# A change to a kernel

A Trainium2 kernel in raw Bass. Each change is traced through the code before it is run; then its result is given, and at the end why.

## The inputs

From the reference program:

~~~python
kernel_name = 'mk_gnn_preln_d4_gnn_r8_c2b613'
~~~

The reference program's inputs, by name, type and shape:

~~~text
x: float32 [1250, 512]
src: int32 [20000]
dst: int32 [20000]
edge_type_2: int32 [20000]
edge_weight: float32 [20000]
node_vec: float32 [1250]
L0_gnn_basis1: float32 [30, 512, 512]
L0_gnn_att1: float32 [2, 30]
L0_gnn_gate_w1: float32 [2, 512, 1]
L0_gnn_root1: float32 [512, 512]
L0_gnn_bias1: float32 [512]
L0_gnn_basis2: float32 [30, 512, 512]
L0_gnn_att2: float32 [2, 30]
L0_gnn_gate_w2: float32 [2, 512, 1]
L0_gnn_root2: float32 [512, 512]
L0_gnn_bias2: float32 [512]
L1_gnn_W0_1: float32 [512, 512]
L1_gnn_W1_1: float32 [512, 512]
L1_gnn_b1: float32 [512]
L1_gnn_W0_2: float32 [512, 512]
L1_gnn_W1_2: float32 [512, 512]
L1_gnn_b2: float32 [512]
L2_gnn_Ws_self: float32 [3, 512, 512]
L2_gnn_Ws_neigh: float32 [3, 512, 512]
L2_gnn_bs: float32 [3, 512]
L3_gnn_W: float32 [4, 512, 128]
L3_gnn_a: float32 [4, 256]
~~~

## The kernel

This version passes the check below. Parts that the changes do not touch are left out, as marked.

~~~python
from contextlib import ExitStack
import numpy as np
import concourse.bass as bass
from concourse import mybir
F32 = mybir.dt.float32
F32R = mybir.dt.float32r
BF16 = mybir.dt.bfloat16
I32 = mybir.dt.int32
U8 = mybir.dt.uint8
ALU = mybir.AluOpType
ACT = mybir.ActivationFunctionType
AX = mybir.AxisListType
NODES, H, EDGES, HEADS, LAT = 1250, 512, 20000, 4, 128
P = 125
NT = NODES // P
# ... lines 16 to 21 left out
PAIRS = BUCKETS // 2
PW = 2 * P
# ... lines 24 to 34 left out
RGCN0, RGCN1, CONV0, CONV1, SAGE0, SAGE1, SAGE2, GAT = range(8)
LAYERS = [RGCN0, RGCN1, CONV0, CONV1, SAGE0, SAGE1, SAGE2]
def is_rgcn(l):
    return l in (RGCN0, RGCN1)
def is_conv(l):
    return l in (CONV0, CONV1)
def is_sage(l):
    return l in (SAGE0, SAGE1, SAGE2)
# ... lines 43 to 49 left out
    return NT * sum(rels(m) for m in range(l) if not is_conv(m))
def rest_tiles_before(l):
    return NT * sum(not is_conv(m) for m in range(l))
def rest_before(l):
    return NT * sum(rels(m) for m in range(l) if not is_conv(m))
def loads_before(l):
# ... lines 56 to 63 stand in the diff
def build(nc, a, out):
    ctx = ExitStack()
    with ctx:
        def sb(name, shape, dt=F32):
            return ctx.enter_context(nc.sbuf_tensor(name, shape, dt))
        def sem(name):
            return ctx.enter_context(nc.semaphore(name))
# ... lines 71 to 73 left out
        weight_d = scratch("adj_weight", [P, PAIRS, PW], F32)
        count_d = scratch("adj_count", [P, PAIRS, PW], BF16)
        sum_d = scratch("adj_sum", [P, NT, NODES], BF16)
        count_rest_d = scratch("count_rest", [P, PAIRS, PW], F32)
        typed_rest_d = scratch("typed_rest", [P, 2, PAIRS, PW], F32)
        total_d = scratch("count_total", [P, PAIRS, PW], F32)
        x_d = scratch("x_resid", [3, NODES, H], F32)
        hin_d = scratch("conv_in", [NODES, H], F32)
        rows_d = scratch("gat_rows", [2, 8, NODES], F32)
        Z_AT, T_AT, SELF_AT, WTS_AT, WORK_AT, SUM_AT, RING_AT, HT_AT, BIAS_AT, END = (
            0, 20480, 26736, 31856, 38000, 41072, 45168, 50168, 51168, 52192)
        arena_at = -(-nc.sbuf_base // 32) * 32
        arena = sb("arena", [128, END])
# ... lines 87 to 101 left out
        w2 = arena[:, SUM_AT:SUM_AT + 2 * KT * H].rearrange("p (r k f) -> p r k f", r=2, k=KT)
        rest_slab = nc.alloc_sbuf_tensor_at("rest_slab", [P, NODES], F32, offset=arena_at + 4 * (WTS_AT + KT * H))
# ... lines 104 to 127 left out
        first_x = arena[:, SUM_AT:SUM_AT + NT * H].rearrange("p (t f) -> p t f", t=NT)
# ... lines 129 to 143 left out
        raw_w = arena[0:P, RING_AT + 1280:RING_AT + 1760].rearrange("p (s c) -> p s c", s=3)
        rel_node = arena[0:P, RING_AT + 1760:RING_AT + 2080].rearrange("p (v c) -> p v c", v=2)
        tile_base = arena[0:P, RING_AT + 2080:RING_AT + 2080 + NT]
        onehots = arena[:, RING_AT + 2096:RING_AT + 2864].bitcast(BF16).rearrange("p (n v c) -> p n v c", n=2, v=6)
        raw_rows = arena[0:P, RING_AT + 2864:RING_AT + 2864 + 5 * PW].rearrange("p (v n c) -> p v n c", v=5, n=2)
        raw_count = arena[0:P, RING_AT + 4114:RING_AT + 4239].bitcast(BF16).rearrange("p (n c) -> p n c", n=2)
# ... lines 150 to 156 stand in the diff
        total = arena[0:P, 6256:12506].bitcast(BF16).rearrange("p (k n) -> p k n", k=NT)
        hh = arena[:, 12512:12512 + NT * HEADS * (LAT + 1)].rearrange("p (t h f) -> p t h f", t=NT, h=HEADS)
        ad_rows = arena[:, 17672:22672].rearrange("p (h c) -> p h c", h=HEADS)
        neg_t = arena[:, 22672:25172].rearrange("p (n c) -> p n c", n=2)
        max_t = arena[0:P, 25172:26422].rearrange("p (k c) -> p k c", k=NT)
        hT_gat = arena[:, RING_AT:RING_AT + NT * KT * P].rearrange("p (t k c) -> p t k c", t=NT, k=KT)
        total_row = arena[0:P, RING_AT:RING_AT + NODES]
        attn_t = arena[:, RING_AT + 1250:RING_AT + 3750].rearrange("p (n c) -> p n c", n=2)
        pos_t = arena[:, SUM_AT:SUM_AT + 3 * NODES].rearrange("p (n c) -> p n c", n=3)
        prod = arena[:, SUM_AT:SUM_AT + 2 * H].rearrange("p (n f) -> p n f", n=2)
        head_rows = wts_flat[:, 0:4 * NODES].rearrange("p (n v c) -> p n v c", n=2, v=2)
        top_rows = wts_flat[0:2 * NT, 4 * NODES:4 * NODES + 2 * P].rearrange("p (n c) -> p n c", n=2)
        score_rows = wts_flat[0:8, KT * H:KT * H + NODES]
        neg_vec = work_flat[0:P, 0:NODES]
# ... lines 171 to 176 left out
        top = small[:, 336:336 + 4 * NT].rearrange("p (h t) -> p h t", h=HEADS)
        score2 = small[:, 512:512 + 8 * NT].rearrange("p (h v t) -> p h v t", h=HEADS, v=2)
# ... lines 179 to 196 left out
        ps = ctx.enter_context(nc.psum_tensor("ps", [128, 8, 512], F32))
        const_ready = sem("const_ready")
        pool_step = sem("pool_step")
        dve_step = sem("dve_step")
# ... lines 201 to 205 left out
        rec_ready = sem("rec_ready")
# ... lines 207 to 239 left out
        first_x_in = sem("first_x_in")
# ... lines 241 to 261 left out
        agg_mm = sem("agg_mm")
# ... lines 263 to 265 left out
        nodes_hot = sem("nodes_hot")
        hot_ready = sem("hot_ready")
        hot_used = sem("hot_used")
        pair_act = sem("pair_act")
        stage_out = [sem(f"stage_out{n}") for n in range(3)]
# ... lines 271 to 277 stand in the diff
        score_mm = sem("score_mm")
        score_row = sem("score_row")
        top_ready = sem("top_ready")
        top_transposed = sem("top_transposed")
        top_row = sem("top_row")
# ... lines 283 to 285 left out
        mask_in = sem("mask_in")
        total_ready = sem("total_ready")
        x3_in = sem("x3_in")
        pos_ready = sem("pos_ready")
        neg_ready = sem("neg_ready")
        below = sem("below")
        expd = sem("expd")
        attn = sem("attn")
# ... lines 294 to 301 stand in the diff
        def hT_tile(g):
            l, t = divmod(g, NT)
            if l == RGCN1:
                return wts_flat[:, KT * P * t:KT * P * (t + 1)].rearrange("p (k c) -> p k c", k=KT) if t < 8 else hT[:, t - 8]
            return hT_gat[:, t] if l == GAT else hT[:, g % 2]
        TOP_ROWS_AT = 3
        def vector_neg(i):
            return i >= (HEADS - 2) * NT and i % 2 == 1
# ... lines 310 to 317 left out
        def agg_before(l):
            return NT * l
# ... lines 320 to 322 left out
            else:
                eng.wait_ge(zact_mm, z_before(GAT) + n - NT * GAT)
        def wait_z_empty(eng, q):
            l = layer_of_z(q)
            if is_conv(l) or l == GAT:
# ... lines 328 to 335 stand in the diff
                b, kh = divmod(n, 2)
                buffers = 4 if n < SUMS_EARLY else 2
                if n >= buffers:
                    sp.wait_ge(basis2_used, n - buffers + 1)
                sp.dma_start(basis2_buffer(n), a["L0_gnn_basis2"][b].rearrange("(p k) f -> p (k f)", p=128)[:, 1024 * kh:1024 * (kh + 1)]
                             ).then_inc(basis2_in[n % 4], 16)
# ... lines 342 to 349 stand in the diff
                sp.dma_start(basis_ring[:, n % 4],
                             a["L0_gnn_basis1"].rearrange("(j b) i f -> j (b i f)", b=2)[j].rearrange("(p x) -> p x", p=128)[:, x0:x0 + 1024]
                             ).then_inc(basis_in[n % 4], 16)
                if n >= SUMS_AT and (n - SUMS_AT) % 3 == 0:
                    load_basis2((n - SUMS_AT) // 3)
# ... lines 355 to 357 left out
            with sp.If(general != 0):
# ... lines 359 to 365 left out
                with sp.Fori(0, NT) as qd:
                    with sp.Fori(0, NT // 2) as qp:
                        sp.wait_ge(raw_pair, 5 * qd + qp + 2)
                        for n, to in enumerate((weight_d, total_d, count_rest_d, typed_rest_d[:, 0], typed_rest_d[:, 1])):
                            sp.dma_start(to[:, bass.ds(5 * qd + qp, 1), :].rearrange("p o n -> p (o n)"), raw_rows[:, n].rearrange("p n c -> p (n c)")).then_inc(raw_stored, 16)
                        sp.dma_start(count_d[:, bass.ds(5 * qd + qp, 1), :].rearrange("p o n -> p (o n)"), raw_count.rearrange("p n c -> p (n c)")).then_inc(raw_stored, 16)
                sp.wait_ge(raw_stored, 96 * PAIRS)
            def load_rests(l):
                wait_tiles(sp, NT * (l + 1))
                for n in range(NT * rels(l)):
# ... lines 376 to 381 left out
                    else:
                        sp.dma_start(rest_slab[:, :].rearrange("p (m c) -> p m c", c=PW), count_rest_d[:, 5 * t:5 * t + 5, :]).then_inc(rest_in, 16)
            with sp.If(general != 0):
                load_rests(RGCN0)
            for n in range(SUMS_PAIRED, NBAS):
                load_basis2(n)
            with sp.If(general != 0):
# ... lines 389 to 404 stand in the diff
                    if k:
                        sp.wait_ge(degree_used, k)
                    sp.dma_start(rest_slab[:, :].rearrange("p (m c) -> p m c", c=PW), total_d[:, 5 * k:5 * k + 5, :]).then_inc(degree_in, 16)
                sp.wait_ge(degree_used, NT)
# ... lines 409 to 416 stand in the diff
            for h in range(HEADS):
                sp.dma_start(ad_rows[:, h, :], rows_d[0, h].partition_broadcast(128)).then_inc(adrow_in, 16)
            def load_head_rows(h):
                sp.wait_ge(top_row, h + 1)
                sp.dma_start(rows_d[1].rearrange("(v h) (t c) -> h v t c", v=2, t=NT)[h], top_rows[:, h % 2, :]).then_inc(rows_stored, 16)
                sp.wait_ge(rows_stored, 16 * (h + 2))
                if h >= 2:
# ... lines 424 to 429 stand in the diff
                for i in range(HEADS * NT):
                    if i >= 1:
                        sp.wait_ge(attn, i)
                    k = i % NT
# ... lines 434 to 445 stand in the diff
            pool.dma_start(att[:, 1, :], a["L0_gnn_att2"].rearrange("r b -> (r b)").partition_broadcast(128)).then_inc(att_in, 16)
            pool.memset(ident[:, :], 0.0).then_inc(pool_step, 1)
            pool.memset(tri, 1.0).then_inc(pool_step, 1)
            pool.memset(ones_f, 1.0).then_inc(const_ready, 1)
            pool.memset(eps[:, :], LN_EPS).then_inc(const_ready, 1)
# ... lines 451 to 463 left out
            def load_layer(l):
                if l == RGCN0:
                    for c in range(2):
                        half = slice(64 * c, 64 * c + 64)
                        pool.dma_start(wts[half, 2], a["L0_gnn_root1"].rearrange("(i c k) f -> c i k f", c=2, k=KT)[c]).then_inc(weights_in, 16)
                        for r in range(2):
                            with nc.allow_non_contiguous_dma(reason="512 gate weights"):
                                pool.dma_start(gate_w[half, 0, :, r], a["L0_gnn_gate_w1"][r].rearrange("(i c k) o -> c i (k o)", c=2, k=KT)[c]).then_inc(weights_in, 16)
# ... lines 472 to 478 left out
                elif is_conv(l):
                    s = str(l - CONV0 + 1)
# ... lines 481 to 483 left out
                elif is_sage(l):
                    pool.dma_start(wts[:, 0], a["L2_gnn_Ws_neigh"][l - SAGE0].rearrange("(k p) f -> p k f", p=128)).then_inc(weights_in, 16)
                    pool.dma_start(wts[:, 2], a["L2_gnn_Ws_self"][l - SAGE0].rearrange("(k p) f -> p k f", p=128)).then_inc(weights_in, 16)
                    pool.dma_start(bias[:, l % 2], a["L2_gnn_bs"][l - SAGE0].partition_broadcast(128)).then_inc(weights_in, 16)
                else:
                    for hd in range(HEADS):
                        pool.dma_start(wts[:, 0, :, hd * LAT:(hd + 1) * LAT],
# ... lines 491 to 507 left out
            pool.wait_ge(rec_ready, 1)
# ... lines 509 to 515 left out
            load_table(NT - 1)
            for l in LAYERS:
                wait_tiles(pool, NT * (l + 1))
                load_layer(l + 1)
                if l == SAGE2:
                    pool.wait_ge(split_done, splits_before(GAT))
# ... lines 522 to 530 stand in the diff
                        for n in range(2):
                            pool.wait_ge(x_stored[n], 16 * 5 * blk)
                    def load(t):
                        load_x(NT * blk + t, rows(a["x"] if blk == 0 else x_d[blk - 1], t))
                        if l == CONV1:
                            pool.dma_start(hin[0:P, t % 2], rows(hin_d, t)).then_inc(hin_in[t % 2], 16)
                    load(0)
                    load(1)
                    for t in range(NT):
                        q = NT * blk + t
                        pool.wait_ge(x_ready, q + 1)
                        pool.dma_start(rows(x_d[blk], t), xin[0:P, q % 2]).then_inc(x_stored[q % 2], 16)
                        if l == RGCN1:
                            pool.wait_ge(h_ready, NT * (l + 1) + t + 1)
                            pool.dma_start(rows(hin_d, t), h_all[0:P, t]).then_inc(hin_stored, 16)
                        if t + 2 < NT:
# ... lines 547 to 552 stand in the diff
            pool.dma_start(selfs[0:P], x_d[2].rearrange("(t p) f -> p t f", p=P)).then_inc(x3_in, 16)
            pool.wait_ge(agg_mm, agg_before(GAT))
            pool.memset(hh[:, :, :, LAT:LAT + 1], 1.0).then_inc(gat_in, 1)
        @block.tensor
        def _(pe):
            pe.wait_ge(const_ready, 6)
# ... lines 559 to 561 left out
            def turn_fields():
                pe.wait_ge(fields_ready, 1)
                for n in range(2):
                    for v in range(4):
                        last = pe.transpose(ps[0:P, 4 + n, v * RP:(v + 1) * RP], fields[:, v, n * HALF:(n + 1) * HALF], ident[0:RP, 0:RP])
                last.then_inc(fields_turned, 1)
            def carry_ranks():
                pe.wait_ge(tails_ready, 1)
                pe.matmul(ps[0:RP, 6, 128:128 + NT], lhsT=same_tile, rhs=tails, start=True, stop=True).then_inc(carry_ready, 1)
            def sum_faults():
                pe.wait_ge(faults_ready, 1)
# ... lines 573 to 578 stand in the diff
            for n in range(NBAS):
                kh, m = divmod(n, BASES)
                j, q = divmod(m, 2)
                if n == BASES:
                    pe.wait_ge(rec_ready, 1)
                    pe.wait_ge(slots_ready, 1)
                pe.wait_ge(basis_in[n % 4], 16 * (n // 4 + 1))
                pe.wait_ge(diag_ready, n // 2 + 1)
                for c in range(2):
# ... lines 588 to 602 stand in the diff
                pe.wait_ge(h_ready, g + 1)
                if g >= 2:
                    pe.wait_ge(hT_ready, g - 1)
                if l == RGCN1 and t >= 2:
                    pe.wait_ge(gate_out, g - 1)
                for k in range(KT):
                    last = pe.transpose(ps[:, g % 2, k * P:(k + 1) * P], h_all[0:P, t, k * 128:(k + 1) * 128], ident[0:P, 0:P])
                last.then_inc(transposed, 1)
            def product(bank, l, t, w, ks=range(KT)):
                g = NT * l + t
                for k in ks:
                    last = pe.matmul(bank, lhsT=hT_tile(g)[:, k, :], rhs=w(k), start=(k == 0), stop=(k == KT - 1))
# ... lines 615 to 637 left out
            def pair(m):
                pe.wait_ge(hot_ready, m + 1)
                if m:
                    pe.wait_ge(pair_act, m)
                hot = hots[:, m % 2]
                for b in range(2):
                    bank = ps[:, 6 + b]
                    for j in range(2):
                        pe.matmul(bank[:, PW:2 * PW], lhsT=hot[:, 1, :, 2 * b + j], rhs=hot[:, 5:7, 0:P, 2 * b + j],
                                  start=(j == 0), stop=(j == 1))
                    for j in range(2):
                        pe.matmul(bank[:, 0:PW], lhsT=hot[:, 0, :, 2 * b + j], rhs=hot[:, 1:3, 0:P, 2 * b + j],
                                  start=(j == 0), stop=(j == 1), skip_group_check=True)
                        for v in (3, 4):
                            last = pe.matmul(bank[:, P:PW], lhsT=hot[:, 0, :, 2 * b + j], rhs=hot[:, v, 0:P, 2 * b + j],
                                             start=False, stop=(j == 1), skip_group_check=True)
                last.then_inc(hot_used, 1)
            def rest_products(l):
                with pe.If(general != 0):
                    if l:
                        pe.wait_ge(agg_out, agg_before(l))
# ... lines 659 to 668 left out
                                                     stop=(r == rels(l) - 1 and k == NT - 1 and s == 1))
                            last.then_inc(rest_used, 1)
                    pe.wait_ge(rest_out, rest_tiles_before(l) + NT)
            def aggregate_tile(l, t):
                g = NT * l + t
                if g >= 2:
# ... lines 675 to 684 stand in the diff
                    for k in range(NT):
                        for r in range(2):
                            for s in range(2):
                                last = pe.matmul(bank, lhsT=wide[0:P, g % 2, k, r, :], rhs=z_rel[0:P, k, r, s, :],
                                                 start=(k == 0 and r == 0 and s == 0),
                                                 stop=(k == NT - 1 and r == 1 and s == 1))
                else:
                    for k in range(NT):
                        for s in range(2):
                            last = pe.matmul(bank, lhsT=counts[0:P, t, k * P:(k + 1) * P], rhs=z_sage[0:P, s, k, :],
                                             start=(k == 0 and s == 0), stop=(k == NT - 1 and s == 1))
                last.then_inc(agg_mm, 1)
            pe.wait_ge(weights_in, 16 * loads_before(RGCN1))
            pe.wait_ge(combined_act, 1)
# ... lines 699 to 704 stand in the diff
                    transpose_tile(RGCN0, t + 1)
# ... lines 706 to 720 stand in the diff
            general = overflowed(pe)
            with pe.If(general != 0):
                with pe.Fori(0, NT) as qd:
                    with pe.Fori(0, NT // 2) as qp:
                        pe.wait_ge(raw_pair, 5 * qd + qp + 1)
                        for bb in range(2):
# ... lines 727 to 740 left out
            pe.wait_ge(weights_in, 16 * loads_before(CONV0))
# ... lines 742 to 753 left out
            pe.wait_ge(split_done, splits_before(CONV0))
# ... lines 755 to 757 left out
            for l in LAYERS[2:]:
# ... lines 759 to 768 left out
                else:
                    pe.wait_ge(split_done, splits_before(l + 1))
                    if l == SAGE0:
                        pe.wait_ge(counts_in, 16)
# ... lines 773 to 775 left out
            def node_scores(t):
# ... lines 777 to 780 left out
                if t == 4:
                    pe.wait_ge(agg_out, agg_before(GAT))
# ... lines 783 to 806 left out
            for h in range(HEADS):
                pe.wait_ge(top_row, max(2, h + 1))
                for k in range(NT):
                    if k == TOP_ROWS_AT and 1 <= h < HEADS - 1:
                        pe.wait_ge(head_out, h)
                        transpose_tops(h + 1)
                    pe.wait_ge(attn, h * NT + k + 1)
                    if k == 0 and h >= 2:
                        pe.wait_ge(head_out, h - 1)
                    for t in range(NT):
                        last = pe.matmul(ps[0:P, 4 * (h % 2) + t // 3, (t % 3) * (LAT + 1):(t % 3 + 1) * (LAT + 1)],
# ... lines 818 to 821 left out
        def _(act):
            act.wait_ge(const_ready, 6)
            act.wait_ge(att_in, 32)
            for b in range(2):
                half = slice(64 * b, 64 * b + 64)
                last = act.activation(att_pair[half], att[half, 0, :].rearrange("p (r j b) -> p j r b", r=2, b=2)[:, :, :, b], ACT.Copy)
                last.then_inc(pairs_ready, 1)
            act.wait_ge(pairs_ready, 2)
            def gather_fields():
# ... lines 831 to 833 left out
                    last = act.activation(rec.rearrange("p (c n) f -> p n f c", n=2)[:, n], ps[0:P, 4 + n, 0:4 * RP].rearrange("p (f c) -> p f c", f=4), ACT.Copy)
                last.then_inc(rec_ready, 1)
            def std(q):
                act.wait_ge(var_ready, q + 1)
                act.activation(mv[0:P, 2:3], mv[0:P, 1:2], ACT.Sqrt, bias=eps[0:P, :]).then_inc(std_ready, 1)
# ... lines 839 to 845 stand in the diff
                    for r in range(2):
                        last = act.activation(wts[0:64, r], ps[64 * r:64 * r + 64, 0:4, :], ACT.Copy)
                    last.then_inc(combined_act, 1)
                if d == 20:
                    act.wait_ge(first_var, 1)
# ... lines 851 to 870 left out
            def high_part(l, t, r=0):
                q = z_before(l) + rels(l) * t + r
                act.wait_ge(zact_mm, q + 1)
                bank = ps[0:P, 2 + q % 2, :]
                if is_rgcn(l):
                    act.activation(z_rel[0:P, t, r, 0, :], bank, ACT.Copy, scale=gates[0:P, (NT * l + t) % 2, r:r + 1]).then_inc(zact_out, 1)
                elif is_sage(l):
                    act.activation(z_sage[0:P, 0, t, :], bank, ACT.Copy).then_inc(zact_out, 1)
                elif is_conv(l):
                    act.activation(zfull[0:P, t, :], bank, ACT.Copy).then_inc(zact_out, 1)
                else:
                    act.activation(hh[0:P, t, :, 0:LAT], bank.rearrange("p (h f) -> p h f", h=HEADS), ACT.Copy).then_inc(zact_out, 1)
            def store_pair(m):
                act.wait_ge(pair_act, m + 1)
                act.dma_start(weight_d[:, m, :], stage_w[:, m % 3].rearrange("p b c -> p (b c)")).then_inc(stage_out[m % 3], 16)
                act.dma_start(count_d[:, m, :], stage_c[:, m % 3].rearrange("p b c -> p (b c)")).then_inc(stage_out[m % 3], 16)
            def empty_pair(m):
                qd, qp = divmod(m, NT // 2)
                act.wait_ge(hot_used, m + 1)
                if m >= 3:
                    act.wait_ge(stage_out[m % 3], 32 * (m // 3))
                both = ps[0:P, 6:8]
                act.activation(typed[0:P, qd, :, PW * qp:PW * (qp + 1)].rearrange("p r (b c) -> p b r c", b=2),
                               both[:, :, PW:2 * PW].rearrange("p b (r c) -> p b r c", r=2), ACT.Copy)
                act.activation(stage_c[:, m % 3], both[:, :, 0:P], ACT.Copy)
                act.activation(stage_w[:, m % 3], both[:, :, P:PW], ACT.Copy).then_inc(pair_act, 1)
                if m:
                    store_pair(m - 1)
            def widen(g):
                t = g % NT
                if g >= 2:
                    act.wait_ge(agg_mm, g - 1)
# ... lines 903 to 926 stand in the diff
            copy_hT(RGCN1, 0)
            for t in range(NT):
                if t + 1 < NT:
                    copy_hT(RGCN1, t + 1)
                open_gates(RGCN1, t)
                high_part(RGCN1, t, 0)
                high_part(RGCN1, t, 1)
                if t < 2:
                    widen(NT + t)
            for t in range(NT):
                if t + 2 < NT:
                    widen(NT + t + 2)
                std(t)
            for l in LAYERS[2:]:
# ... lines 941 to 945 left out
                if l in (CONV1, SAGE2):
                    blk0 = NT * (RGCN1, CONV1, SAGE2).index(l)
# ... lines 948 to 953 left out
            act.activation(score_rows[:, 8 * P:NODES], ps[0:8, 7, 0:2 * P], ACT.Copy).then_inc(score_row, 1)
# ... lines 955 to 974 left out
            for i in range(HEADS * NT):
                act.wait_ge(below, i + 1)
                act.activation(pos_t[0:P, i % 3], pos_t[0:P, i % 3], ACT.Exp, scale=-1.0).then_inc(expd, 1)
                if i + 2 < HEADS * NT:
                    below_pos(i + 2)
                if i % NT == TOP_ROWS_AT and 1 <= i // NT < HEADS - 1:
                    copy_top_rows(i // NT + 1)
        @block.vector
        def _(dve):
# ... lines 984 to 1041 left out
            def sum_basis2(n):
                b, kh = divmod(n, 2)
                dve.wait_ge(basis2_in[n % 4], 16 * (n // 4 + 1))
                if n >= 2:
                    dve.wait_ge(basis2_used, n - 1)
                half = basis2_buffer(n).rearrange("p (k f) -> p k f", k=2)
                for r in range(2):
                    w = w2[:, r, 2 * kh:2 * kh + 2, :]
                    coef = att[:, 1, r * BASES + b:r * BASES + b + 1]
                    if b == 0:
                        last = dve.tensor_scalar(w, half, coef, None, ALU.mult)
                    else:
                        last = dve.scalar_tensor_tensor(w, half, coef, w, ALU.mult, ALU.add)
# ... lines 1055 to 1061 stand in the diff
            for t in range(NT):
                last = dve.bn_aggr(first_mv[:, t, 0:2], first_stats[:, t, :])
            last.then_inc(first_var, 1)
            dve.wait_ge(first_std, 1)
            step(dve.reciprocal(first_mv[:, :, 3], first_mv[:, :, 2]))
            for t in range(NT):
                last = dve.tensor_scalar(first_x[0:P, t], first_x[0:P, t], first_mv[:, t, 0:1], first_mv[:, t, 3:4], ALU.subtract, ALU.mult)
            step(last)
            for t in range(NT):
                last = dve.tensor_scalar(h_all[0:P, t].rearrange("p (k c i) -> p k c i", k=KT, c=2),
                                         first_x[0:P, t].rearrange("p (i c k) -> p k c i", c=2, k=KT), 0.0, None, ALU.max)
# ... lines 1073 to 1076 left out
            for n in range(SUMS_FIRST):
                sum_basis2(n)
# ... lines 1079 to 1103 left out
            def low_part(l, t, r=0):
                q = z_before(l) + rels(l) * t + r
                dve.wait_ge(zact_out, q + 1)
                bank = ps[0:P, 2 + q % 2, :]
                if is_rgcn(l):
                    ins = dve.scalar_tensor_tensor(z_rel[0:P, t, r, 1, :], bank, gates[0:P, (NT * l + t) % 2, r:r + 1],
                                                   z_rel[0:P, t, r, 0, :], ALU.mult, ALU.subtract)
                else:
                    ins = dve.tensor_tensor(z_sage[0:P, 1, t, :], bank, z_sage[0:P, 0, t, :], ALU.subtract)
                ins.then_inc(split_done, 1)
            def self_term(l, t):
                v = NT * l + t
                dve.wait_ge(zvec_mm, v + 1)
                bank = ps[0:P, 4 + v % 2, :]
                if is_conv(l):
                    dve.scalar_tensor_tensor(selfs[0:P, t], bank, node_scale[0:P, t:t + 1], bias[0:P, l % 2, :],
                                             ALU.mult, ALU.add).then_inc(zvec_out, 1)
                else:
                    dve.tensor_tensor(selfs[0:P, t], bank, bias[0:P, l % 2, :], ALU.add).then_inc(zvec_out, 1)
            for t in range(NT):
                split_edges(t)
                for i in range(NT // 2):
                    heat(NT // 2 * t + i)
# ... lines 1127 to 1140 stand in the diff
                started = [0]
                def first(ins):
                    started[0] += 1
                    ins.then_inc(raw_step, 1)
                    dve.wait_ge(raw_step, started[0])
                w = raw_in[:, 3 * EC:]
# ... lines 1147 to 1160 left out
                with dve.Fori(0, NT) as qd:
                    with dve.Fori(0, NT // 2) as qp:
                        done = [0]
                        def mark(ins):
                            done[0] += 1
                            ins.then_inc(raw_step, 1)
                        def wait_marks():
                            dve.wait_ge(raw_step, started[0] + (5 * qd + qp) * per_pair + done[0])
# ... lines 1169 to 1185 left out
                        for v in range(3):
                            if v < 2:
                                near = typed[0:P, bass.ds(qd, 1), v, :].rearrange("p o n -> p (o n)")[:, bass.ds(qp * PW, PW)].rearrange("p (n c) -> p n c", n=2)
# ... lines 1189 to 1202 left out
            def epilogue(l, t):
                g = NT * l + t
                dve.wait_ge(agg_mm, g + 1)
                bank = ps[0:P, 6 + g % 2, :]
                tmp = ht_tmp[0:P, t % 2]
                if is_sage(l):
                    ins = dve.scalar_tensor_tensor(tmp, bank, inv_deg[0:P, t:t + 1], selfs[0:P, t], ALU.mult, ALU.add)
                else:
                    ins = dve.tensor_tensor(tmp, bank, selfs[0:P, t], ALU.add)
# ... lines 1212 to 1217 left out
                if l in (CONV0, SAGE0, SAGE1):
                    dve.tensor_scalar(h_all[0:P, t], tmp, 0.0, None, ALU.max).then_inc(h_ready, 1)
                    return
                q = NT * (RGCN1, CONV1, SAGE2).index(l) + t
                x = xin[0:P, q % 2]
                dve.wait_ge(x_in[q % 2], 16 * (q // 2 + 1))
                if l == CONV1:
# ... lines 1225 to 1243 left out
            dve.wait_ge(weights_in, 16 * loads_before(CONV0))
            late = NBAS - SUMS_PAIRED
            for t in range(NT):
                epilogue(RGCN0, t)
                for n in range(SUMS_PAIRED + late * t // NT, SUMS_PAIRED + late * (t + 1) // NT):
                    sum_basis2(n)
# ... lines 1250 to 1254 left out
                self_term(RGCN1, t)
            add_rests(RGCN1)
            for t in range(NT):
                epilogue(RGCN1, t)
            def score_weights(n):
                v, kp = divmod(n, 2)
                if n == 0:
                    dve.wait_ge(weights_in, 16 * loads_before(GAT + 1))
                    dve.wait_ge(a_in, 32)
                step(dve.tensor_tensor(prod, wts[:, 0, 2 * kp:2 * kp + 2, :], a_both[:, v:v + 1, :].broadcast_to([128, 2, H]), ALU.mult))
                step(dve.tensor_reduce(score_w[:, 2 * kp:2 * kp + 2, 4 * v:4 * v + 4], prod.rearrange("p k (h f) -> p k h f", h=HEADS), AX.X, ALU.add))
                dve.engine_nop().then_inc(score_w_ready, 1)
            dve.wait_ge(node_in, 16)
            dve.wait_ge(hin_stored, 16 * NT)
            for l in LAYERS[2:]:
                dve.wait_ge(weights_in, 16 * loads_before(l + 1))
                for t in range(NT):
                    if not is_conv(l):
                        low_part(l, t)
                    self_term(l, t)
                    if l == CONV0:
                        dve.tensor_tensor_reduce(sums[:, t, :], typed[0:P, t, 0, :], typed[0:P, t, 1, :],
                                                 1.0, 0.0, ALU.add, ALU.add, inv_deg[0:P, t:t + 1]).then_inc(typed_summed, 1)
                if l == SAGE0:
# ... lines 1279 to 1282 left out
                        dve.wait_ge(degree_used, NT)
                    step(dve.tensor_scalar(inv_deg[0:P, :], inv_deg[0:P, :], 1.0, None, ALU.max))
                    step(dve.reciprocal(inv_deg[0:P, :], inv_deg[0:P, :]))
                add_rests(l)
                for t in range(NT):
# ... lines 1288 to 1294 stand in the diff
            dve.tensor_scalar(minus_dst[0:P], score[0:P, :, 0:4], -1.0, None, ALU.mult)
            dve.tensor_scalar(minus_slope_dst[0:P], score[0:P, :, 0:4], -SLOPE, None, ALU.mult)
            def tile_top(h, t):
                step(dve.tensor_tensor_reduce(max_t, mask[:, :, t * P:(t + 1) * P], ad_rows[0:P, h, :].rearrange("p (k c) -> p k c", k=NT),
                                              1.0, NEG, ALU.add, ALU.max, top[0:P, h, t:t + 1]))
# ... lines 1300 to 1305 left out
            dve.wait_ge(adrow_in, 16 * HEADS)
# ... lines 1307 to 1310 left out
            def finish_head(h):
                dve.wait_ge(attn_used, NT * (h + 1))
                b0 = 4 * (h % 2)
                den = ps[0:P, b0:b0 + 3, 0:3 * (LAT + 1)].rearrange("p n (c f) -> p n c f", c=3)[:, :, :, LAT]
                step(dve.tensor_scalar(rden[0:P, 0:9].rearrange("p (n c) -> p n c", n=3), den, 1e-30, None, ALU.max))
                step(dve.tensor_scalar(rden[0:P, 9:10], ps[0:P, b0 + 3, LAT:LAT + 1], 1e-30, None, ALU.max))
                step(dve.reciprocal(rden[0:P], rden[0:P]))
                for t in range(NT):
                    c0 = (t % 3) * (LAT + 1)
# ... lines 1320 to 1326 stand in the diff
                if vector_neg(i):
                    dve.tensor_scalar(neg_vec, head_rows[0:P, h % 2, 1, :], minus_slope_dst[0:P, k, h:h + 1], 0.0,
                                      ALU.add, ALU.max).then_inc(neg_ready, 1)
                    dve.wait_ge(neg_ready, sum(vector_neg(j) for j in range(i + 1)))
                dve.wait_ge(pos_ready, i + 1)
                neg = neg_vec if vector_neg(i) else neg_t[0:P, i % 2]
                dve.tensor_tensor(pos_t[0:P, i % 3], pos_t[0:P, i % 3], neg, ALU.min).then_inc(below, 1)
            def attention(count, ready):
                smaller(0)
                for i in range(HEADS * NT):
                    if i + 1 < HEADS * NT:
# ... lines 1338 to 1345 left out
                    if i // NT + 2 < HEADS:
# ... lines 1347 to 1349 left out
                finish_head(HEADS - 1)
            steps_before = steps[0]
            with dve.If(general == 0):
                attention(lambda i: total[:, i % NT, :], lambda i: None)
# ... lines 1354 to 1361 left out
def kernel(**inputs):
# ... lines 1363 to 1370 left out
    out = nc.dram_tensor("out_x", (NODES, H), F32, kind="ExternalOutput").ap()
# ... lines 1372 to 1374 left out
~~~

## The check

Each version is built for the chip and then run in the instruction-level simulator with its race detector on. The run must end, and the outputs must be finite and agree with the reference within bounds. A version can fail by a data race, a semaphore race, a deadlock, NaN or inf, wrong values, a read of memory that it has not written, or a refusal by the build. The simulator fills memory that was never written with NaN and refuses most reads of bytes that still belong to an earlier tile. The race detector takes semaphore waits and drains, with what follows from them, as order. Queue order serves between TensorE's matmuls and transposes, except in the row-tile case below; on another engine it does not order a compute instruction's write after an earlier compute instruction's read, whatever the distance. It also counts as data races, when nothing orders them, two engines on one PSUM bank and 32-partition quadrant, reads included; two matmuls from different row tiles of one tiling mode into one bank and quadrant; and two Pool instructions in which different Q7 cores both read or both write the same 16 partitions, the cores being counted from each operand's start partition. A wait on an engine's compute instruction covers its earlier compute instructions. Most reads of SBUF or PSUM bytes last written under another tensor's name are refused, padding included.

## Change 1, to the kernel above

~~~diff
--- before.py
+++ after.py
@@ -56,8 +56,8 @@
     return sum(7 if m == RGCN0 else 4 if m in (RGCN1, GAT) else 3 for m in range(l))
 def columns_before(t):
     return 0 if t == 0 else min(EC, 16 * t + LATE)
-SUMS_FIRST = 10
-SUMS_PER_TILE = 2
+SUMS_FIRST = 6
+SUMS_PER_TILE = 3
 SUMS_EARLY = SUMS_FIRST + 5 * SUMS_PER_TILE
 SUMS_PAIRED = SUMS_FIRST + NT * SUMS_PER_TILE
 SUMS_AT = 30
@@ -150,7 +150,8 @@
         raw_wbf = arena[0:P, RING_AT + 4240:RING_AT + 4320].bitcast(BF16)
         raw_wrest = arena[0:P, RING_AT + 4320:RING_AT + 4480]
         zfull = arena[:, 0:NT * H].rearrange("p (k f) -> p k f", k=NT)
-        sums = arena[0:P, 10240:16490].bitcast(BF16).rearrange("p (k n) -> p k n", k=NT)
+        adjacency = arena[0:P, 5120:17620].rearrange("p (t n) -> p t n", t=NT)
+        sums = arena[0:P, SUM_AT:SUM_AT + 6250].bitcast(BF16).rearrange("p (k n) -> p k n", k=NT)
         z_sage = rounded("z_sage", [128, 2, NT, H], 0)
         counts = rounded("counts", [128, NT, NODES], 10240)
         mask = arena[0:P, 0:6250].bitcast(BF16).rearrange("p (k n) -> p k n", k=NT)
@@ -271,7 +272,7 @@
         typed_summed = sem("typed_summed")
         sum_stored = sem("sum_stored")
         counts_in = sem("counts_in")
-        slab_in = [sem(f"slab_in{n}") for n in range(4)]
+        adjacency_in = sem("adjacency_in")
         gat_in = sem("gat_in")
         a_in = sem("a_in")
         score_w_ready = sem("score_w_ready")
@@ -294,8 +295,6 @@
         attn_used = sem("attn_used")
         head_out = sem("head_out")
         stored = sem("stored")
-        def slab(n):
-            return arena[0:P, 5120 + NODES * (n % 4):5120 + NODES * (n % 4 + 1)]
         def basis2_buffer(n):
             n = n % 4 if n < SUMS_EARLY else n % 2
             return basis2_near[:, n] if n < 2 else basis2_far[:, n]
@@ -328,8 +327,12 @@
                 eng.wait_ge(zact_out, q + 1)
             else:
                 eng.wait_ge(split_done, splits_before(l) + q - z_before(l) + 1)
+        MOST_ROWS = 120
         @block.sync
         def _(sp):
+            def move(to, source, done):
+                sp.dma_start(to[0:MOST_ROWS], source[0:MOST_ROWS]).then_inc(done, 16)
+                sp.dma_start(to[MOST_ROWS:P], source[MOST_ROWS:P]).then_inc(done, 16)
             for v, name in enumerate(("src", "dst", "edge_type_2", "edge_weight")):
                 sp.dma_start(raw[:, v, :].bitcast(I32) if v < 3 else raw[:, v, :], a[name].rearrange("(p c) -> p c", p=RP)).then_inc(edge_in, 16)
             def load_basis2(n):
@@ -342,8 +345,8 @@
             for n in range(NBAS):
                 kh, m = divmod(n, BASES)
                 j, q = divmod(m, 2)
-                if n == 6:
-                    sp.dma_start(first_x[0:P], a["x"].rearrange("(t p) f -> p t f", p=P)).then_inc(first_x_in, 16)
+                if n == 16:
+                    move(first_x, a["x"].rearrange("(t p) f -> p t f", p=P), first_x_in)
                 if n >= 4:
                     sp.wait_ge(basis_used, n - 3)
                 x0 = 2048 * kh + 1024 * q
@@ -389,16 +392,12 @@
                 load_rests(RGCN1)
             for n in range(3):
                 sp.wait_ge(stage_out[n], 32 * len(range(n, PAIRS, 3)))
-            for n in range(2 * NT):
-                t = n % NT
-                if n == 0:
-                    sp.wait_ge(agg_mm, agg_before(CONV0))
-                if n >= 4:
-                    sp.wait_ge(agg_mm, agg_before(CONV0) + n - 3)
-                sp.dma_start(slab(n).rearrange("p (m c) -> p m c", c=PW), weight_d[:, 5 * t:5 * t + 5, :]).then_inc(slab_in[n % 4], 16)
-                if n == 3:
-                    sp.wait_ge(typed_summed, NT)
-                    sp.dma_start(sum_d, sums).then_inc(sum_stored, 16)
+            sp.wait_ge(agg_mm, agg_before(CONV0))
+            for n in range(2):
+                half = slice(5 * n, 5 * n + 5)
+                move(adjacency[:, half].rearrange("p t n -> p (t n)"), weight_d[:, 25 * n:25 * n + 25, :].rearrange("p m c -> p (m c)"), adjacency_in)
+            sp.wait_ge(typed_summed, NT)
+            move(sum_d, sums, sum_stored)
             with sp.If(general != 0):
                 sp.wait_ge(agg_mm, agg_before(SAGE0))
                 for k in range(NT):
@@ -409,8 +408,9 @@
                 for l in (SAGE0, SAGE1, SAGE2):
                     load_rests(l)
             sp.wait_ge(agg_mm, agg_before(GAT))
-            sp.dma_start(mask.rearrange("p k n -> p (k n)"), count_d.rearrange("p m c -> p (m c)")).then_inc(mask_in, 16)
-            sp.dma_start(total, sum_d).then_inc(total_ready, 16)
+            sp.wait_ge(sum_stored, 32)
+            move(mask.rearrange("p k n -> p (k n)"), count_d.rearrange("p m c -> p (m c)"), mask_in)
+            move(total, sum_d, total_ready)
             sp.wait_ge(score_row, 1)
             sp.dma_start(rows_d[0], score_rows).then_inc(rows_stored, 16)
             sp.wait_ge(rows_stored, 16)
@@ -424,6 +424,9 @@
                     sp.wait_ge(expd, NT * (h - 1))
                 for v in range(2):
                     sp.dma_start(head_rows[:, h % 2, v, :], rows_d[1, 4 * v + h].partition_broadcast(128)).then_inc(headrow_in[h % 2], 16)
+            def store_head(h):
+                sp.wait_ge(head_out, h + 1)
+                move(out.rearrange("(t p) f -> p t f", p=P)[:, :, h * LAT:(h + 1) * LAT], selfs[:, :, h * LAT:(h + 1) * LAT], stored)
             load_head_rows(0)
             load_head_rows(1)
             with sp.If(general != 0):
@@ -434,12 +437,16 @@
                     sp.dma_start(total_row.rearrange("p (m c) -> p m c", c=PW), total_d[:, 5 * k:5 * k + 5, :]).then_inc(total_in, 16)
                     if i % NT == TOP_ROWS_AT + 3 and 1 <= i // NT < HEADS - 1:
                         load_head_rows(i // NT + 1)
+                for h in range(HEADS):
+                    store_head(h)
             with sp.Else():
+                store_head(0)
                 load_head_rows(2)
+                store_head(1)
                 load_head_rows(3)
-            sp.wait_ge(head_out, HEADS)
-            sp.dma_start(out.rearrange("(t p) f -> p t f", p=P), selfs[0:P]).then_inc(stored, 16)
-            sp.wait_ge(stored, 16)
+                store_head(2)
+                store_head(3)
+            sp.wait_ge(stored, 32 * HEADS)
         @block.gpsimd
         def _(pool):
             pool.dma_start(att[:, 0, :], a["L0_gnn_att1"].rearrange("r b -> (r b)").partition_broadcast(128)).then_inc(att_in, 16)
@@ -522,9 +529,6 @@
                     for v in range(2):
                         pool.dma_start(a_both[:, v].rearrange("p (h f) -> p h f", h=HEADS),
                                        a["L3_gnn_a"][:, (1 - v) * LAT:(2 - v) * LAT].partition_broadcast(128)).then_inc(a_in, 16)
-                if l == CONV0:
-                    pool.wait_ge(sum_stored, 16)
-                    pool.dma_start(counts[0:P, :, :].rearrange("p t n -> p (t n)"), count_d.rearrange("p m c -> p (m c)")).then_inc(counts_in, 16)
                 if l in (RGCN1, CONV1, SAGE2):
                     blk = (RGCN1, CONV1, SAGE2).index(l)
                     if blk:
@@ -547,6 +551,9 @@
                             load(t + 2)
                     if l == RGCN1:
                         pool.wait_ge(hin_stored, 16 * NT)
+                    if l == CONV1:
+                        pool.wait_ge(agg_mm, agg_before(SAGE0))
+                        pool.dma_start(counts[0:P, :, :].rearrange("p t n -> p (t n)"), count_d.rearrange("p m c -> p (m c)")).then_inc(counts_in, 16)
             pool.wait_ge(x_stored[0], 16 * 15)
             pool.wait_ge(x_stored[1], 16 * 15)
             pool.wait_ge(transposed, NT * (GAT + 1))
@@ -573,6 +580,7 @@
                 pe.matmul(ps[:, 6, 256:260], lhsT=ones_f[0:RP, :], rhs=faults, start=True, stop=True).then_inc(faults_summed, 1)
             def turn_places():
                 pe.wait_ge(places_ready, 1)
+                pe.wait_ge(rec_ready, 1)
                 for n in range(2):
                     last = pe.transpose(ps[0:P, 4 + n, 4 * RP:5 * RP], fields[:, 4, n * HALF:(n + 1) * HALF], ident[0:RP, 0:RP])
                 last.then_inc(places_turned, 1)
@@ -588,15 +596,14 @@
                     last = pe.matmul(ps[:, 4 * kh + 2 * q + c, :], lhsT=diag[:, n // 2 % 4, :], rhs=basis_ring[:, n % 4, 512 * c:512 * (c + 1)],
                                      start=(j == 0), stop=(j == BASES // 2 - 1))
                 last.then_inc(basis_used, 1)
-                if n == 6:
+                if n == 1:
                     spread_firsts()
+                    turn_fields()
+                if n == 3:
+                    carry_ranks()
                 if n == 9:
-                    turn_fields()
-                if n == 15:
-                    carry_ranks()
-                if n == 21:
                     sum_faults()
-                if n == 25:
+                if n == 11:
                     turn_places()
             def transpose_tile(l, t):
                 g = NT * l + t
@@ -675,10 +682,10 @@
                     pe.wait_ge(agg_out, g - 1)
                 bank = ps[0:P, 6 + g % 2, :]
                 if is_conv(l):
-                    n = (l - CONV0) * NT + t
-                    pe.wait_ge(slab_in[n % 4], 16 * (n // 4 + 1))
+                    if l == CONV0:
+                        pe.wait_ge(adjacency_in, 64)
                     for k in range(NT):
-                        last = pe.matmul(bank, lhsT=slab(n)[:, k * P:(k + 1) * P], rhs=zfull[0:P, k, :],
+                        last = pe.matmul(bank, lhsT=adjacency[:, t, k * P:(k + 1) * P], rhs=zfull[0:P, k, :],
                                          start=(k == 0), stop=(k == NT - 1))
                 elif is_rgcn(l):
                     pe.wait_ge(widened, g + 1)
@@ -699,6 +706,7 @@
             transpose_tile(RGCN0, 0)
             pe.wait_ge(combined_act, 2)
             pe.wait_ge(combined_dve, 1)
+            pair(0)
             low, up = (0, 1), (2, 3)
             for t in range(NT):
                 if t + 1 < NT:
@@ -706,15 +714,16 @@
                 pe.wait_ge(hT_ready, t + 1)
                 gate_product(RGCN0, t)
                 z_product(RGCN0, t, 0)
-                pair(5 * t)
+                pair(5 * t + 1)
                 z_product(RGCN0, t, 1, low)
-                pair(5 * t + 1)
+                pair(5 * t + 2)
                 z_product(RGCN0, t, 1, up)
-                pair(5 * t + 2)
+                pair(5 * t + 3)
                 self_product(RGCN0, t, low)
-                pair(5 * t + 3)
+                pair(5 * t + 4)
                 self_product(RGCN0, t, up)
-                pair(5 * t + 4)
+                if t + 1 < NT:
+                    pair(5 * t + 5)
             pe.wait_ge(pair_act, PAIRS)
             pe.wait_ge(split_done, splits_before(RGCN1))
             pe.wait_ge(zvec_out, NT)
@@ -839,7 +848,7 @@
             for d in range(BASES):
                 if d >= 4:
                     act.wait_ge(basis_used, 2 * (d - 3))
-                if d == 8:
+                if d == 5:
                     gather_fields()
                 if d == 18:
                     act.wait_ge(basis_used, BASES)
@@ -903,24 +912,25 @@
                 act.activation(wide[0:P, g % 2], typed[0:P, :, :, t * P:(t + 1) * P], ACT.Copy).then_inc(widened, 1)
             copy_hT(RGCN0, 0)
             for t in range(NT):
+                empty_pair(5 * t)
                 if t + 1 < NT:
                     copy_hT(RGCN0, t + 1)
                 open_gates(RGCN0, t)
                 if t == 6:
                     act.wait_ge(basis2_used, SUMS_EARLY)
                 high_part(RGCN0, t, 0)
-                empty_pair(5 * t)
                 empty_pair(5 * t + 1)
+                empty_pair(5 * t + 2)
                 high_part(RGCN0, t, 1)
-                for i in range(2, 5):
-                    empty_pair(5 * t + i)
+                empty_pair(5 * t + 3)
+                empty_pair(5 * t + 4)
             store_pair(PAIRS - 1)
             general = overflowed(act)
             with act.If(general != 0):
                 act.wait_ge(raw_stored, 96 * PAIRS)
+            widen(0)
             for n in range(3):
                 act.wait_ge(stage_out[n], 32 * len(range(n, PAIRS, 3)))
-            widen(0)
             widen(1)
             for t in range(2, NT):
                 widen(t)
@@ -1055,7 +1065,7 @@
                 last.then_inc(basis2_used, 1)
             dve.wait_ge(places_turned, 1)
             dve.tensor_copy(slot.rearrange("p (c n) -> p n c", n=2), ps[0:P, 4:6, 4 * RP:5 * RP]).then_inc(slots_ready, 1)
-            dve.wait_ge(first_x_in, 16)
+            dve.wait_ge(first_x_in, 32)
             for t in range(NT):
                 last = dve.bn_stats(first_stats[:, t, :], first_x[0:P, t])
             step(last)
@@ -1127,14 +1137,13 @@
                     if t == 0 and i == 1:
                         dve.wait_ge(basis_used, NBAS)
                         dve.tensor_copy(wts[64:128, 1], ps[64:128, 4:8, :]).then_inc(combined_dve, 1)
-                    if i == 0:
-                        sum_basis2(SUMS_FIRST + 2 * t)
+                    if i % 2 == 0:
+                        sum_basis2(SUMS_FIRST + SUMS_PER_TILE * t + i // 2)
                     if i == 1:
                         low_part(RGCN0, t, 0)
                     if i == 3:
                         low_part(RGCN0, t, 1)
                     if i == 4:
-                        sum_basis2(SUMS_FIRST + 2 * t + 1)
                         self_term(RGCN0, t)
             def all_edges():
                 dve.wait_ge(raw_ready, 64)
@@ -1288,7 +1297,7 @@
                     epilogue(l, t)
                     if l == SAGE2 and 1 <= t <= 4:
                         score_weights(t - 1)
-            dve.wait_ge(mask_in, 16)
+            dve.wait_ge(mask_in, 32)
             step(dve.tensor_scalar(mask, mask, 0.0, NEG, ALU.is_equal, ALU.mult))
             dve.wait_ge(score_mm, NT)
             step(dve.tensor_copy(score[0:P].rearrange("p t v -> p (t v)"), ps[0:P, 4, 0:8 * NT]))
@@ -1320,7 +1329,7 @@
                     x = selfs[0:P, t, h * LAT:(h + 1) * LAT]
                     last = dve.scalar_tensor_tensor(x, ps[0:P, b0 + t // 3, c0:c0 + LAT], rden[0:P, t:t + 1], x, ALU.mult, ALU.add)
                 last.then_inc(head_out, 1)
-            dve.wait_ge(total_ready, 16)
+            dve.wait_ge(total_ready, 32)
             dve.wait_ge(x3_in, 16)
             def smaller(i):
                 h, k = divmod(i, NT)
~~~

### Trace

1. Hunks in diff order.
 - `SUMS_FIRST` 10→6 and `SUMS_PER_TILE` 2→3, so `SUMS_EARLY` 20→21 and `SUMS_PAIRED` 30→36.
 - `adjacency` is new at arena columns 5120:17620. `sums` moves from 10240:16490 to `SUM_AT` (41072:47322).
 - `adjacency_in` replaces `slab_in`, and `slab()` goes.
 - `move` splits a DMA into rows 0:120 and 120:125, two increments of 16.
 - `first_x` loads at n == 16 instead of 6.
 - The slab loop is replaced by two half loads and `move(sum_d, sums, sum_stored)`.
 - `mask` and `total` are loaded by `move` after `sum_stored` 32. The output is stored per head.
 - Pool: the `sum_stored` wait and `counts` load leave CONV0; the load goes to the end of CONV1, after `agg_mm` 40.
 - PE: the preparation steps sit at n = 1, 3, 9, 11, with a `rec_ready` wait in `turn_places`. Conv aggregation reads `adjacency`. `pair` runs one step earlier.
 - ACT: gather at d == 5, new `empty_pair` order, `widen(0)` before the stage waits.
 - DVE: waits become 32, and `sum_basis2` runs three times a tile.

2. Can the basis2 ring stall? `d == 18` waits `basis_used, BASES`, and 2·(18−3) = 30, which agrees with BASES = 30 and NBAS = 60. In the basis loop, n = 30, 33, …, 57 issue loads 0..9. Load 9 waits `basis2_used` 9−4+1 = 6, which sums 0..5 supply before the tile loop. Sum 6 runs at t = 0, i = 0, ahead of the `basis_used, NBAS` wait at i = 1. No stall.

3. Does the odd `SUMS_EARLY` break slots? Load 20 uses slot 0 (last user 16, wait 17). Load 21 uses slot 1 (last user 17, wait 20). Load 22 uses slot 0 (last user 20, wait 21). ACT's t == 6 wait for 21 is met by sum 20 = 6+3·4+2, in DVE tile 4. The last in-tile sum is 6+27+2 = 35. Sound.

4. Preparation steps on PE. Their relative order is still spread, fields, carry, faults, places. ACT's d == 5 waits `basis_used` 4, which PE posts at n = 3 before `carry_ranks`. `gather_fields` needs the n = 1 transposes. `turn_places` writes banks 4 and 5, which ACT reads in the gather; the new `pe.wait_ge(rec_ready, 1)` orders that. The basis matmuls use banks 0..3 until n = 30. The DVE producers are left out, but the relative waits do not change. `first_x` at n = 16 has its count raised to 32 at its reader.

5. Pair order. `pair(0)` writes banks 6 and 7 after `combined_act` 2 and `combined_dve` 1, so the readers of banks 4..7 are done. It needs `hot_ready` 1, from `heat(0)` at i = 0. In tile t, ACT empties 5t first, and `pair(5t+1)` needs that. Then comes `high_part(t,0)`, followed by 5t+1 and 5t+2. `high_part(t,1)` needs the `up` product, which PE issues after `pair(5t+2)`, needing only 5t+1 emptied. DVE's `self_term(t)` needs `self_product(up)`, issued before `pair(5t+5)`. At t = 9 the guard stops at `pair(49)`. No cycle. `widen(0)` now precedes the stage waits; where the stages lie is left out, so nothing is concluded there.

6. Adjacency. `sp.wait_ge(agg_mm, agg_before(CONV0))` is 20, so the RGCN1 readers of z (0:20480) are finished. Each half is 25·250 = 6250 = 5·1250 columns. Four DMAs give 64, the value PE waits for. `zfull` ends at 5120 and `typed` starts at 20480, so neither is touched. `counts` at 10240:22740 waits `agg_mm` 40, after all conv reads of `adjacency`; the CONV0 reads of `typed` precede that through DVE's epilogues.

7. `sums` at its new place: the write side. DVE writes 41072:47322 in the CONV0 loop. The old contents are `w2` (41072:45168) and the ring from 45168. The RGCN1 epilogues waited `agg_mm` up to 20, and those aggregations follow the z products on PE, so PE's reads are done. `typed_summed` reaches 10 before `move(sum_d, sums, sum_stored)` reads it.

8. `sums`: who overwrites it next, and what orders that after the DMA's read? `prod = arena[:, SUM_AT:SUM_AT + 2 * H]` is 41072:42096, inside `sums`. `score_weights(t - 1)` runs in the SAGE2 epilogue loop at t = 1..4 and writes `prod` on DVE. Its waits are `weights_in` and `a_in`, both raised by Pool DMAs. Pool's lines before those loads are `wait_tiles`, `load_layer` and `split_done`, plus earlier waits such as `x_ready`, `h_ready`, `x_stored`, `hin_stored` and `agg_mm`; the `pool.wait_ge(sum_stored, 16)` that once stood there is deleted.

9. Could another chain carry `sum_stored` to DVE? In the earlier code the chain was `sum_stored` → Pool → `counts_in` → PE at SAGE0 → DVE. Now the wait right in front of the `counts` load is for `agg_mm` 40. The printed wait on `sum_stored` is SP's `sp.wait_ge(sum_stored, 32)`, which stands after `agg_mm` 70, later than SAGE2 tile 0..3 work, and its effect reaches DVE only through `mask_in`, waited after the whole layer loop. The adjacency DMAs come earlier on the same queue, and the Trainium skill's DMA page says completion is not ordered by the issuing engine: only the full semaphore count shows that a transfer is done. So the DMA read of `sums` and the DVE write of `prod` at 41072:42096 have no order.

10. The same holds at the ring end: `hT_gat` starts at 45168 and overlaps 45168:47322 of `sums`. It is filled for GAT; its copy lines are left out, so this only adds weight. `pos_t` at 41072:44822 comes still later.

11. Output and tail. `store_head(0)` needs `head_out` 1; `load_head_rows(2)` follows PE's `head_out` 1 wait anyway. The same pattern holds for head 3. Each store reads its own 128 columns of `selfs`, while later heads write others. The final count is 4·32 = 128. `mask` and `total` wait `agg_mm` 70 and their readers wait 32. No fault.

12. Weighing: the ring, pair order, adjacency and counts close. The open pairs are the `sums` store to `sum_d` against DVE's `prod` write and, by step 10, against the fill of `hT_gat`, writes after a DMA read that no printed wait covers. The values would probably be right in time, since the DMA is issued layers earlier, but the detector goes by order. The forecast is a data race reported at `score_weights` in SAGE2.

Verdict before the run: it fails with a data race (chance of passing: 12 in 100).

### Result

The version failed with a data race.

~~~text
RaceCondition: Single-core race (core 0)
WRITE(arena) without proper synchronization with prior op READ(arena) that updates sum_stored to 16, but this WRITE only waited on sum_stored >= 0. The prior op is SDMA packets on HWDGE queue of SP (qSPDynamicHW) engines 0,1,2,3,4,5,6,7,8,9,10,11,12,13,14 (#130 on engine 0).
Prior Instruction I-454 :  SP DMACopy wait:S[typed_summed]>=10 out=[dt.bfloat16@adj_sum_set:[[12500, 120], [1, 12500]]] in=[dt.bfloat16@arena_set+82144:[[104384, 120], [1, 12500]]] queue=qSPDynamicHW mode=Copy oob_is_err=True cce_op=AluOpType.bypass single_packet=False ant_dge_precooked=True  update:S[sum_stored]+=16
Current Instruction I-11432 : DVE TensorTensor wait:S[a_in]>=32 out=[dt.float32@arena_set+41072:[[52192, 128], [1, 1024]]] in=[dt.float32@arena_set+31856:[[52192, 128], [1, 1024]], dt.float32@arena_set+40048:[[52192, 128], [0, 2], [1, 512]]] op=AluOpType.mult  update:S[dve_step]++1
~~~

## Trying a fix

Steps 8 and 9 found it: I-454 reads `sums` (bf16 offset 82144, column 41072); I-11432 writes `prod` there without `sum_stored`. The deleted Pool wait set it off. Restoring it at 32 before `counts` covers `prod` and step 10's `hT_gat`, tile 0 included.

~~~diff
--- before.py
+++ after.py
@@ -554,4 +554,5 @@
                     if l == CONV1:
                         pool.wait_ge(agg_mm, agg_before(SAGE0))
+                        pool.wait_ge(sum_stored, 32)
                         pool.dma_start(counts[0:P, :, :].rearrange("p t n -> p (t n)"), count_d.rearrange("p m c -> p (m c)")).then_inc(counts_in, 16)
             pool.wait_ge(x_stored[0], 16 * 15)
~~~

Pool passes 32 only when both parts of `sums` are stored. `counts_in` carries that to PE before SAGE0 aggregation, and `agg_mm` carries it to DVE's epilogues, ahead of `prod` and the GAT transposes. The store needs only CONV0's `typed_summed`, so no cycle forms. The split mask, total and output transfers in the tail have yet to run under the detector; their counts close, but a hidden race there remains possible. Chance of passing: 85 in 100.

The patched version passed the check.

The run confirms that restoring Pool's wait cures the fault; nothing was run on a chip. The `counts` load, which shares no column with the new `sums`, now also waits for the store. "needs only CONV0's `typed_summed`" is false: SP first waits for `agg_mm` 20, still without a cycle.

## Why change 1 failed

An engine's write over a DMA's source must be ordered after the DMA's read, and a wait that carries the DMA's full count gives that order: the message shows that wait missing, and the Trainium skill's DMA page agrees that the full count shows completion. Before the change `sums` lay at 10240:16490, apart from `prod`, and Pool waited `sum_stored` before loading `counts` over it. The change moved `sums` onto the columns of `prod` and also dropped that wait, so "The deleted Pool wait set it off" names only half of it. On a chip the store is issued layers earlier, so damage is unlikely but not excluded; not run.

The trace in hindsight. The forecast of a data race at `score_weights` was right, and steps 8 and 9 decided it.

Step 9's "only through `mask_in`" is too narrow: `adrow_in` and `total_ready` also follow SP's wait and are waited on DVE, but after the layer loop too, so its conclusion stands. The counts recompute: 6250 columns for `sums`, 64 for `adjacency_in`, 70 for `agg_before(GAT)`, 128 for the final `stored`.

Step 2 inferred BASES = 30 from the waits, and step 6 took `typed` at `T_AT`; those definitions are left out. Step 10's overlap of `hT_gat` with 45168:47322 is real, but its copy lines are unprinted. The patched version keeps the overlap and passes, with `sum_stored` carried to PE through `counts_in` before the SAGE0 aggregation. The closings of steps 2 to 6 and 11 fit the pass.

To carry over. When a buffer that a DMA reads is moved onto a region that is later reused, or an old wait on that DMA's semaphore goes, list every view over the buffer's columns and find for each later writer an order after the DMA's read, such as a wait that carries the DMA's full count directly or through a chain.
